# A change to a kernel

A Trainium2 kernel in raw Bass. Each change is traced through the code before it is run; then its result is given, and at the end why.

## The inputs

From the reference program:

~~~python
kernel_name = 'mk_gnn_preln_d4_gnn_r16_e0aee0'
~~~

The reference program's inputs, by name, type and shape:

~~~text
x: float32 [6250, 16]
src: int32 [206250]
dst: int32 [206250]
edge_attr_16: float32 [206250, 16]
edge_attr_6: float32 [206250, 6]
L0_gnn_W_gcn: float32 [16, 48]
L0_gnn_W1: float32 [48, 32]
L0_gnn_b1: float32 [32]
L0_gnn_W2: float32 [32, 16]
L0_gnn_b2: float32 [16]
L1_gnn_W1: float32 [6, 64]
L1_gnn_b1: float32 [64]
L1_gnn_W2: float32 [64, 256]
L1_gnn_b2: float32 [256]
L1_gnn_bias: float32 [16]
L1_gnn_gamma: float32 [16]
L1_gnn_beta: float32 [16]
L2_gnn_W1: float32 [64, 32]
L2_gnn_b1: float32 [64]
L2_gnn_W2: float32 [16, 64]
L2_gnn_b2: float32 [16]
L3_gnn_W_msg: float32 [16, 256]
L3_gnn_b_msg: float32 [256]
L3_gnn_W_attn: float32 [16, 256]
L3_gnn_b_attn: float32 [256]
~~~

## The kernel

This version passes the check below. Parts that the changes do not touch are left out, as marked.

~~~python
from contextlib import ExitStack
import concourse.bass as bass
from concourse import mybir
from concourse.alu_op_type import AluOpType as ALU
F32 = mybir.dt.float32
BF16 = mybir.dt.bfloat16
F16 = mybir.dt.float16
I32 = mybir.dt.int32
ACT = mybir.ActivationFunctionType
AX = mybir.AxisListType
P = 128
N = 6250
C = -(-N // P)
NP = C * P
E = 206250
L = -(-E // P)
D = 16
J = 26
NB = L // J
J3 = 13
NB3 = L // J3
T2 = 18
# ... lines 23 to 27 left out
NC = 7
NBLK = 8
GW = 4
NPIECE = 3
GP = 3
JP = J - GP * GW
assert NB * J == L and NB % 2 == 0 and NB3 * J3 == L and NB3 % 2 == 0
class Chain:
    def __init__(self, eng, sem):
        self.eng, self.sem, self.n, self.base = eng, sem, 0, 0
    def do(self, ins):
        ins.then_inc(self.sem, 1)
        self.n += 1
        return self.n
    def wait(self, n):
        self.eng.wait_ge(self.sem, self.base + n)
    def sync(self):
        self.eng.wait_ge(self.sem, self.base + self.n)
    def to(self, ins):
        self.do(ins)
        self.sync()
    def tell(self, sem):
        self.sync()
        self.eng.sem_inc(sem, 1)
    def loop(self, i, per):
        self.start, self.per, self.base = self.n, per, i * per
    def end(self, turns):
        assert self.n - self.start == self.per, (self.n - self.start, self.per)
        self.n, self.base = self.start + turns * self.per, 0
def gnn_kernel(nc, a, out):
# ... lines 58 to 60 left out
    def ps(name, shape, c, dt=F32):
        return c.enter_context(nc.psum_tensor(name, shape, dt))
    def sem(name, c=ctx):
# ... lines 64 to 70 stand in the diff
    run_max = dram("run_max", (P * L, S3 // 3))
    run_den = dram("run_den", (P * L, S3 // 3))
    run_num = dram("run_num", (P * L, S3 // 3))
    merged = dram("merged", (NP, T2))
    src_key = dram("src_key", (L, P), F16)
    src_blk8 = dram("src_blk8", (L, P), F16)
    with ctx:
        ident = sb("ident", [P, P])
# ... lines 79 to 84 left out
        agg = sb("agg", [P, C, D])
        tmp = sb("tmp", [P, C, D])
# ... lines 87 to 105 left out
        srci = sb("srci", [P, L], I32)
        pieces = sb("pieces", [P, NPIECE, NC * NBLK, D], BF16)
        key_of = sb("key_of", [P, NC])
        blk_of = sb("blk_of", [P, 1])
        pick = sb("pick", [P, D])
# ... lines 111 to 132 left out
                def _(e):
                    for s in used:
                        e.sem_clear(s)
            sems.close()
            used.clear()
        def block_cols(i, b):
            return bass.ds(i * (2 * J) + b * J, J)
# ... lines 140 to 150 left out
            def of(self, per, more):
                return self.k * per + more if self.i is None else self.i * (2 * per) + (self.k * per + more)
            def half(self, per, more):
                return self.k // 2 * per + more if self.i is None else self.i * per + (self.k // 2 * per + more)
            def cols(self, size=J, more=0):
                return bass.ds(self.of(size, more), size)
            def plus(self, d):
                return At(self.k + d, self.i)
        def walk(e, n, step, ch=None, per=0, head=0, tail=2):
# ... lines 160 to 170 left out
        def bank_free(k, banks, per):
            last = k - banks if k >= banks else max(q for q in range(per) if q % banks == k) - per
            return last + 1 + banks
        c, sbl, psl, seml = stage("prep")
        with c:
# ... lines 176 to 201 left out
            with nc.Block() as block:
# ... lines 203 to 325 left out
                def _(e):
# ... lines 327 to 333 left out
                    e.wait_ge(s_mm, NB + 2)
                    e.sem_inc(s_cnt, 1)
# ... lines 336 to 341 left out
                def _(e):
                    e.wait_ge(s_deg, 2)
                    e.activation(dinv[:, :], v1[:, :], ACT.Sqrt).then_inc(s_sqrt, 1)
# ... lines 345 to 357 stand in the diff
                        ch.to(e.tensor_tensor(h[:, :, :], tmp[:, :, :], tmp[:, :, :], ALU.mult))
                        ch.to(e.tensor_reduce(v2[:, :], h[:, :, :], AX.X, ALU.add))
                        ch.tell(s_var)
                        e.wait_ge(s_std, 1)
                        ch.to(e.reciprocal(v1[:, :], v1[:, :]))
                        ch.to(e.tensor_tensor(tmp[:, :, :], tmp[:, :, :], bc_f(v1), ALU.mult))
# ... lines 364 to 384 stand in the diff
                            e.wait_ge(s_row, 1)
                            for q in range(C):
                                e.indirect_dma_start(out=starts, out_offset=indices(first_edge, q), in_=row[:, q, :],
                                                     in_offset=None, bounds_check=P * L - 1,
                                                     oob_is_err=False).then_inc(s_begin, 16)
                            e.wait_ge(s_tab, 16)
                            e.indirect_dma_start(out=at_run[:, :], out_offset=None, in_=tab[2],
                                                 in_offset=indices(first_node, 0)).then_inc(s_at, 16)
                            e.wait_ge(s_begin, 16 * C)
                            e.wait_ge(s_at, 16)
                            e.indirect_dma_start(out=starts, out_offset=indices(run_start, 0), in_=at_run[:, :],
                                                 in_offset=None, bounds_check=P * L - 1,
                                                 oob_is_err=False).then_inc(s_at, 16)
# ... lines 398 to 403 stand in the diff
        s_turns = sem("turns")
        def turn_wait(e, s, value):
            e.wait_ge(s, value)
            e.sem_inc(s_turns, 1)
        def indices(idx, b):
            return bass.IndirectOffsetOnAxis(ap=idx[:, b:b + 1], axis=0)
        def scan_block(e, ch, cols, msg, run, before):
            for f in range(D):
                ch.do(e.tensor_tensor_scan(run[:, :, f], same[:, cols], msg[:, :, f], before[:, J - 1, f:f + 1],
                                           ALU.mult, ALU.add))
        def node_sums(k, last):
            c, sbl, psl, seml = stage(f"sums{k}")
# ... lines 416 to 426 left out
                    def _(e):
                        e.transpose(pa[0:D, 0:P], last, ident[:, :]).then_inc(s_t, 1)
                        e.wait_ge(s_sh, 1)
                        e.transpose(pb[:, 0:D], shifted[:, :], ident[0:D, 0:D]).then_inc(s_back, 1)
# ... lines 431 to 455 left out
                    def _(e):
                        e.wait_ge(s_cd, 16)
                        e.dma_start(more[:, :, :], by_node(corr[k])).then_inc(s_more, 16)
        norm_and_table(0)
        c, sbl, psl, seml = stage("gcn")
        with c:
# ... lines 462 to 477 left out
                seml(f"{n}0", f"{n}1") for n in ("rows", "got", "run", "st", "kept"))
            run_rows = runs[0].rearrange("(p l) f -> p l f", p=P)
            with nc.Block() as block:
                @block.sync
                def _(e):
                    def load_rows(at):
                        cols = bass.ds(at.of(J, JP), J - JP)
                        for t, rows in ((key, src_key), (blk, src_blk8)):
                            e.dma_start(t[at.b].rearrange("p g n -> p (g n)"),
                                        rows[cols, :].rearrange("l n -> (l n)")[None, :].to_broadcast([P, (J - JP) * P])
                                        ).then_inc(s_rows[at.b], 16)
# ... lines 489 to 512 left out
                def _(e):
# ... lines 514 to 518 left out
                    def chosen(at, g):
                        q = (at.b * GP + g) % 2
                        if g == 0:
                            e.wait_ge(s_rows[at.b], at.half(32, 32))
                        e.wait_ge(s_acc, at.of(GP, g + 1))
                        for n in range(NC):
                            hit = e.tensor_scalar(hot[q][:, n, :], key[at.b][:, g, :], key_of[:, n:n + 1], None, ALU.is_equal)
                        hit.then_inc(s_hot, 1)
                    def mask(at, g):
                        q = (at.b * GP + g) % 2
                        e.wait_ge(s_acc, at.of(GP, g + 3))
                        e.wait_ge(s_sel, at.of(GP, g + 1))
                        e.scalar_tensor_tensor(out=held[q][:, :], in0=blk[at.b][:, g, :], scalar=blk_of[:, 0:1],
                                               in1=pacc[q][:, :], op0=ALU.is_equal, op1=ALU.mult).then_inc(s_mask, 1)
# ... lines 533 to 557 stand in the diff
                    ch.do(e.tensor_scalar(v2[:, :], v2[:, :], 1e-5, None, ALU.max))
                    ch.tell(s_deg)
# ... lines 560 to 562 left out
                def _(e):
                    e.wait_ge(s_clear, 1)
                    e.sem_inc(s_mm, 2)
                    e.sem_inc(s_acc, 2)
                    e.sem_inc(s_sel, 2)
                    def summed(at, g):
                        q = (at.b * GP + g) % 2
                        turn_wait(e, s_hot, at.of(GP, g + 1))
# ... lines 571 to 577 left out
                        mm.then_inc(s_acc, 1)
                    def picked(at, g):
                        q = (at.b * GP + g) % 2
                        turn_wait(e, s_mask, at.of(GP, g + 3))
                        turn_wait(e, s_moved, at.of(GP, g + 1))
                        for j in range(GW):
                            mm = e.matmul(psel[q][:, j * D:(j + 1) * D], held[q][:, j * P:(j + 1) * P], pick[:, :],
                                          start=True, stop=True)
                        mm.then_inc(s_sel, 1)
                    def counted(at):
# ... lines 588 to 607 stand in the diff
                    def moved(at, g):
                        q = (at.b * GP + g) % 2
                        if g == 0 and at.k >= 2:
                            e.wait_ge(s_run[at.b], at.half(1, 0))
                        e.wait_ge(s_sel, at.of(GP, g + 3))
                        e.copy(got[at.b][:, JP + g * GW:JP + (g + 1) * GW, :].rearrange("p j f -> p (j f)"),
                               psel[q][:, 0:GW * D]).then_inc(s_moved, 1)
                    def low_digits(at, j0, j1):
                        for j in range(j0, j1):
                            if j == 0:
                                e.wait_ge(s_lo, at.of(1, 0))
                            e.activation(apart2[:, j, :], iota_f[:, :], ACT.Square, scale=-1.0,
                                         bias=src_lo[:, bass.ds(at.of(J, j), 1)]).then_inc(s_sq, 1)
                        if j1 == J:
                            e.wait_ge(s_sq, at.of(J, J))
                            e.wait_ge(s_mm, at.of(1, 1))
# ... lines 624 to 634 stand in the diff
                    e.activation(dis[:, :], v2[:, :], ACT.Sqrt).then_inc(s_sqrt, 1)
            banks.close()
            node_sums(0, run[1][:, J - 1, :])
        c, sbl, psl, seml = stage("gcn_nodes")
        with c:
            G = 7
            Wg, W1, b1 = sbl("Wg", [D, 48]), sbl("W1", [48, 32]), sbl("b1", [32, 1])
            W2 = sbl("W2", [33, D])
            part = [sbl(f"part{b}", [P, G, D]) for b in range(2)]
            aT, fT, uT = sbl("aT", [D, G * P]), sbl("fT", [48, G * P]), sbl("uT", [33, G * P])
            pt, pf, pu = ([psl(f"{n}{q}") for q in range(2)] for n in "tfu")
            po = psl("o")
            s_w, s_v, s_part, s_t, s_at, s_f, s_ft, s_u, s_ut, s_o, s_free = seml(
                "w", "v", "part", "t", "at", "f", "ft", "u", "ut", "o", "free")
            split = ((0, 4), (4, 7))
            with nc.Block() as block:
                @block.sync
                def _(e):
                    for t, n in ((Wg[:, :], "L0_gnn_W_gcn"), (W1[:, :], "L0_gnn_W1"),
                                 (b1[:, :], "L0_gnn_b1"), (W2[0:32, :], "L0_gnn_W2"), (W2[32:33, :], "L0_gnn_b2")):
                        e.dma_start(t, a[n]).then_inc(s_w, 16)
# ... lines 656 to 681 left out
                def _(e):
                    e.wait_ge(s_w, 80)
                    with e.Fori(0, C // G) as i:
# ... lines 685 to 698 left out
                        for g in range(G):
                            mm = e.matmul(po[:, g * D:(g + 1) * D], uT[:, g * P:(g + 1) * P], W2[:, :],
                                          start=True, stop=True)
                        mm.then_inc(s_o, 1)
                @block.scalar
                def _(e):
                    e.wait_ge(s_w, 80)
                    with e.Fori(0, C // G) as i:
                        for q, (lo, hi) in enumerate(split):
                            e.wait_ge(s_u, i * 2 + (q + 1))
                            e.activation(uT[0:32, lo * P:hi * P], pu[q][0:32, 0:(hi - lo) * P], ACT.Relu,
                                         bias=b1[:, 0:1]).then_inc(s_ut, 1)
        renew_semaphores()
# ... lines 712 to 848 stand in the diff
        with c:
            bias, gamma, beta = (sbl(n, [P, D]) for n in ("bias", "gamma", "beta"))
            part, mean, std = (sbl(n, [P, D]) for n in ("part", "mean", "std"))
            pm, pv = psl("m"), psl("v")
            s_w, s_v, s_p, s_m, s_std = seml("w", "v", "p", "m", "std")
            def bc_n(t):
                return t[:, None, :].to_broadcast([P, C, D])
            with nc.Block() as block:
                @block.sync
                def _(e):
                    for t, n in ((bias, "bias"), (gamma, "gamma"), (beta, "beta")):
                        e.dma_start(t[:, :], a[f"L1_gnn_{n}"].to_broadcast([P, D])).then_inc(s_w, 16)
                @block.tensor
                def _(e):
                    for k, t in enumerate((pm, pv)):
                        e.wait_ge(s_p, k + 1)
                        e.matmul(t[:, 0:D], ones[:, :], part[:, :], start=True, stop=True).then_inc(s_m, 1)
                @block.scalar
                def _(e):
                    e.wait_ge(s_m, 2)
                    e.activation(std[:, :], pv[:, 0:D], ACT.Sqrt, bias=eps[:, 0:1], scale=1.0 / N).then_inc(s_std, 1)
# ... lines 870 to 896 left out
        c, sbl, psl, seml = stage("sheaf")
        H2 = 64
        JH = J // 2
        NW = 4
        with c:
# ... lines 902 to 928 left out
                seml(f"{n}0", f"{n}1") for n in ("idx", "begun", "got_a", "got_b", "run", "st", "kept"))
# ... lines 930 to 934 left out
            JA = 2 * parts[0][1]
# ... lines 936 to 997 left out
                    def hidden(at, g):
                        q = (at.b * NG + g) % 2
                        turn_wait(e, s_gTc, at.of(NG, g + 3))
                        turn_wait(e, s_zc, at.of(NG, g + 1))
                        e.matmul(pz[q][:, 0:2 * P], Wz[:, :], gT[q][:, :], start=True, stop=True).then_inc(s_z, 1)
# ... lines 1003 to 1129 left out
                    def high_digits(at, half):
                        hi = src_hi[:, bass.ds(at.of(J, half * JH), JH)]
                        ch.do(e.tensor_tensor(hot_hi[half][:, :, :], iota_f[:, None, 0:C].to_broadcast([P, JH, C]),
                                              hi[:, :, None].to_broadcast([P, JH, C]), ALU.is_equal))
# ... lines 1134 to 1230 left out
        c, sbl, psl, seml = stage("attn")
        CH = D * D
        TAKES = {"act": (1, 3, 5), "dve": (0, 2, 4, 6, 7, 8, 9, 10, 11, 12)}
        BANKS = {"act": 1, "dve": 3}
# ... lines 1235 to 1237 left out
        with c:
# ... lines 1239 to 1255 left out
            s_idx, s_ef, s_got, s_sc = (seml(f"{n}0", f"{n}1") for n in ("idx", "ef", "got", "sc"))
# ... lines 1257 to 1294 left out
                    def gather(at):
                        turn_wait(e, s_idx[at.b], at.half(16, 16))
                        for j in range(J3):
                            e.indirect_dma_start(out=got[at.b][:, j, :], out_offset=None, in_=tab[3],
                                                 in_offset=indices(idx[at.b], j)).then_inc(s_got[at.b], 16)
# ... lines 1300 to 1453 left out
            G = 7
# ... lines 1455 to 1463 left out
            with nc.Block() as block:
# ... lines 1465 to 1489 left out
                def _(e):
                    e.wait_ge(s_put, 16)
                    e.dma_start(more[:, :, :], by_node(merged)).then_inc(s_more, 16)
                    e.wait_ge(s_more, 16)
# ... lines 1494 to 1502 left out
                def _(e):
# ... lines 1504 to 1550 left out
                    for k in range(C // G):
# ... lines 1552 to 1557 left out
                        e.sem_inc(s_done, 1)
# ... lines 1559 to 1563 left out
                    ch.to(e.tensor_tensor(x[:, :, :], x[:, :, :], agg[:, :, :], ALU.add))
        c, sbl, psl, seml = stage("store")
        s_out, = seml("out")
        with nc.Block() as block:
            @block.sync
# ... lines 1569 to 1575 stand in the diff
def kernel(**inputs):
    import numpy as np
    import concourse.bacc as bacc
    from concourse.bass_utils import run_bass_kernel_spmd
    got = {k: np.asarray(v) for k, v in inputs.items()}
# ... lines 1581 to 1584 left out
    src = np.concatenate([got["src"], np.full(pad, NP - 1, np.int32)])
    dst = np.concatenate([[-1], got["dst"], np.full(pad, NP - 1), [-1]]).astype(np.int32)
    nodes = np.concatenate([got["x"], np.zeros((NP - N, D), np.float32)])
    arrays = {
        "x": np.ascontiguousarray(nodes.reshape(C, P, D).transpose(1, 0, 2)),
        "src": src.reshape(P, L),
        "srcT": np.ascontiguousarray(src.reshape(P, L).T).reshape(P, L),
        "dst": np.stack([dst[p * L:p * L + L + 2] for p in range(P)]),
        "ef16": edges(got["edge_attr_16"]),
        "ef6": edges(got["edge_attr_6"]),
# ... lines 1595 to 1600 stand in the diff
    nc = bacc.Bacc("TRN2", target_bir_lowering=False, num_devices=1)
    a = {k: nc.dram_tensor(f"in_{k}", v.shape, mybir.dt.from_np(v.dtype), kind="ExternalInput").ap()
         for k, v in arrays.items()}
# ... lines 1604 to 1608 left out
~~~

## The check

Each version is built for the chip and then run in the instruction-level simulator with its race detector on. The run must end, and the outputs must be finite and agree with the reference within bounds. A version can fail by a data race, a semaphore race, a deadlock, NaN or inf, wrong values, a read of memory that it has not written, or a refusal by the build. The simulator fills memory that was never written with NaN and refuses most reads of bytes that still belong to an earlier tile.

## Change 1, to the kernel above

~~~diff
--- before.py
+++ after.py
@@ -64,7 +64,7 @@
         return c.enter_context(nc.semaphore(name))
     def dram(name, shape, dt=F32):
         return nc.dram_tensor(name, shape, dt, kind="Internal").ap()
-    tab = [dram(f"tab{k}", (NP, T2 if k == 2 else D)) for k in range(4)]
+    tab = [dram(f"tab{k}", (NP, (D, 2 * D, T2, D)[k])) for k in range(4)]
     runs = [dram(f"runs{k}", (P * L, D)) for k in range(3)]
     corr = [dram(f"corr{k}", (NP, D)) for k in range(3)]
     starts = dram("starts", (P * L, T2))
@@ -345,13 +345,22 @@
         def norm_and_table(k):
             c, sbl, psl, seml = stage(f"norm{k}")
             with c:
-                row = sbl("row", [P, C, T2]) if k == 2 else tmp if k == 0 else h
+                row = sbl("row", [P, C, T2 if k == 2 else 2 * D]) if k in (1, 2) else tmp if k == 0 else h
                 s_v, s_var, s_std, s_row, s_tab, s_begin, s_at = seml("v", "var", "std", "row", "tab", "begin", "at")
                 at_run = sbl("at_run", [P, T2])
+                if k == 1:
+                    NT = -(-C // NBLK)
+                    wide_b2 = sbl("wide_b2", [P, NBLK, D])
+                    hT = sbl("hT", [P, NT, P])
+                    pT, pB = [psl(f"turn{q}") for q in range(2)], [psl(f"times{q}") for q in range(2)]
+                    s_w, s_zero, s_h, s_t, s_hT, s_b = seml("w", "zero", "h", "t", "hT", "b")
                 with nc.Block() as block:
                     @block.vector
                     def _(e):
                         ch = Chain(e, s_v)
+                        if k == 1:
+                            ch.do(e.memset(wide_b2[:, :, :], 0.0))
+                            ch.tell(s_zero)
                         ch.to(e.tensor_reduce(v1[:, :], x[:, :, :], AX.X, ALU.add))
                         ch.to(e.tensor_scalar(v1[:, :], v1[:, :], 1.0 / D, None, ALU.mult))
                         ch.to(e.tensor_tensor(tmp[:, :, :], x[:, :, :], bc_f(v1), ALU.subtract))
@@ -364,21 +373,58 @@
                         ch.to(e.tensor_scalar(h[:, :, :], tmp[:, :, :], 0.0, None, ALU.max))
                         if k == 0:
                             ch.do(e.tensor_tensor(row[:, :, :], h[:, :, :], bc_f(dinv), ALU.mult))
+                        if k == 1:
+                            e.sem_inc(s_h, 1)
+                            ch.do(e.tensor_copy(row[:, :, 0:D], h[:, :, :]))
                         if k == 2:
                             ch.do(e.tensor_copy(row[:, :, 0:D], h[:, :, :]))
                             ch.do(e.tensor_copy(row[:, :, D:D + 1], dis[:, :, None]))
                             ch.do(e.memset(row[:, :, D + 1:T2], 1.0))
-                        ch.tell(s_row)
-                        if k == 0:
-                            ch.to(e.tensor_copy(pieces[:, 0, 0:C, :], row[:, :, :]))
-                            ch.to(e.tensor_tensor(agg[:, :, :], row[:, :, :], pieces[:, 0, 0:C, :], ALU.subtract))
+                        if k != 1:
+                            ch.tell(s_row)
+                        if k in (0, 1):
+                            whole = row if k == 0 else h
+                            ch.to(e.tensor_copy(pieces[:, 0, 0:C, :], whole[:, :, :]))
+                            ch.to(e.tensor_tensor(agg[:, :, :], whole[:, :, :], pieces[:, 0, 0:C, :], ALU.subtract))
                             ch.to(e.tensor_copy(pieces[:, 1, 0:C, :], agg[:, :, :]))
                             ch.to(e.tensor_tensor(agg[:, :, :], agg[:, :, :], pieces[:, 1, 0:C, :], ALU.subtract))
                             ch.to(e.tensor_copy(pieces[:, 2, 0:C, :], agg[:, :, :]))
+                        if k == 1:
+                            for q in range(2):
+                                e.wait_ge(s_b, q + 1)
+                                n0, n1 = q * 4 * NBLK, min(C, (q + 1) * 4 * NBLK)
+                                ch.do(e.tensor_copy(row[:, n0:n1, D:], pB[q][:, 0:(n1 - n0) * D].rearrange(
+                                    "p (c f) -> p c f", f=D)))
+                            ch.tell(s_row)
                     @block.scalar
                     def _(e):
                         e.wait_ge(s_var, 1)
                         e.activation(v1[:, :], v2[:, :], ACT.Sqrt, bias=eps[:, 0:1], scale=1.0 / D).then_inc(s_std, 1)
+                        if k == 1:
+                            for q in range(2):
+                                e.wait_ge(s_t, q + 1)
+                                n0, n1 = q * 4, min(NT, (q + 1) * 4)
+                                e.copy(hT[:, n0:n1, :].rearrange("p n m -> p (n m)"),
+                                       pT[q][:, 0:(n1 - n0) * P]).then_inc(s_hT, 1)
+                    if k == 1:
+                        @block.tensor
+                        def _(e):
+                            e.wait_ge(s_h, 1)
+                            for q in range(2):
+                                for n in range(q * 4, min(NT, (q + 1) * 4)):
+                                    n0, n1 = n * NBLK, min(C, (n + 1) * NBLK)
+                                    mm = e.transpose(pT[q][0:(n1 - n0) * D, n % 4 * P:(n % 4 + 1) * P],
+                                                     h[:, n0:n1, :].rearrange("p c f -> p (c f)"), ident[:, :])
+                                mm.then_inc(s_t, 1)
+                            e.wait_ge(s_w, 16 * NBLK)
+                            for q in range(2):
+                                e.wait_ge(s_hT, q + 1)
+                                for n in range(q * 4, min(NT, (q + 1) * 4)):
+                                    c = min(C, (n + 1) * NBLK) - n * NBLK
+                                    mm = e.matmul(pB[q][:, n % 4 * P:n % 4 * P + c * D], hT[0:c * D, n, :],
+                                                  wide_b2[0:c * D, 0:c, :].rearrange("p b f -> p (b f)"),
+                                                  start=True, stop=True)
+                                mm.then_inc(s_b, 1)
                     if k == 2:
                         @block.gpsimd
                         def _(e):
@@ -398,6 +444,11 @@
                             e.wait_ge(s_at, 32)
                     @block.sync
                     def _(e):
+                        if k == 1:
+                            e.wait_ge(s_zero, 1)
+                            for b in range(NBLK):
+                                e.dma_start(wide_b2[b * D:(b + 1) * D, b, :],
+                                            a["L1_gnn_b2"].rearrange("k (i o) -> (k i) o", i=D)).then_inc(s_w, 16)
                         e.wait_ge(s_row, 1)
                         e.dma_start(by_node(tab[k]), row[:, :, :]).then_inc(s_tab, 16)
                         e.wait_ge(s_tab, 16)
@@ -533,25 +584,28 @@
                     def high_digits(at):
                         e.wait_ge(s_mm, at.of(1, 1))
                         one_hot(e, digits[at.b][:, :, P:], src_hi, at.cols(), C).then_inc(s_hi, 1)
-                    def by_matmul(at, between=()):
-                        for g in range(GP + 1):
-                            if g < GP:
-                                chosen(at, g)
-                            for make in between[g:g + 1]:
-                                make()
-                            if g >= 1:
-                                mask(at, g - 1)
+                    def ahead(at, g):
+                        mask(at, g)
+                        nxt, g = (at, g + 2) if g + 2 < GP else (at.plus(1), g + 2 - GP)
+                        if nxt.k < NB:
+                            chosen(nxt, g)
                     def step(at):
-                        if at.k < NB - 1:
-                            by_matmul(at.plus(1), [lambda: high_digits(at)])
-                        else:
-                            high_digits(at)
+                        more = at.k < NB - 1
+                        if more:
+                            for g in range(GP - 1):
+                                ahead(at.plus(1), g)
                         e.wait_ge(s_got[at.b], at.half(16 * JP, 16 * JP))
                         e.wait_ge(s_moved, at.of(GP, GP + 2))
                         e.wait_ge(s_kept[at.b], at.half(1, 1))
                         scan_block(e, ch, at.cols(), got[at.b], run[at.b], run[1 - at.b])
                         ch.tell(s_run[at.b])
-                    by_matmul(At(0))
+                        if more:
+                            ahead(at.plus(1), GP - 1)
+                        high_digits(at)
+                    for g in range(2):
+                        chosen(At(0), g)
+                    for g in range(GP):
+                        ahead(At(0), g)
                     walk(e, NB, step, ch, D)
                     e.wait_ge(s_mm, NB + 2)
                     ch.to(e.tensor_tensor(v2[:, :], cnt_d[:, :], pcnt[:, 0:C], ALU.add))
@@ -588,20 +642,23 @@
                         turn_wait(e, s_hi, at.of(1, 1))
                         turn_wait(e, s_lo, at.of(1, 1))
                         count(e, pcnt, digits[at.b]).then_inc(s_mm, 1)
-                    def by_matmul(at):
-                        summed(at, 0)
-                        for g in range(1, GP):
-                            summed(at, g)
-                            picked(at, g - 1)
                     def step(at):
+                        nxt = at.plus(1)
                         if at.k < NB - 1:
-                            by_matmul(at.plus(1))
-                        counted(at)
+                            summed(nxt, 0)
+                        picked(at, GP - 1)
                         if at.k < NB - 1:
-                            picked(at.plus(1), GP - 1)
-                    by_matmul(At(0))
-                    picked(At(0), GP - 1)
-                    walk(e, NB, step)
+                            for g in range(1, GP):
+                                summed(nxt, g)
+                                picked(nxt, g - 1)
+                        if at.k > 0:
+                            counted(at.plus(-1))
+                    summed(At(0), 0)
+                    for g in range(1, GP):
+                        summed(At(0), g)
+                        picked(At(0), g - 1)
+                    walk(e, NB, step, head=2)
+                    counted(At(NB - 1))
                 @block.scalar
                 def _(e):
                     e.sem_inc(s_moved, 2)
@@ -624,11 +681,12 @@
                             e.activation(digits[at.b][:, :, 0:P], apart2[:, :, :], ACT.Relu, scale=-1.0,
                                          bias=ones[:, 0:1]).then_inc(s_lo, 1)
                     def step(at):
+                        moved(at, GP - 1)
                         for g in range(GP):
                             low_digits(at, J * g // GP, J * (g + 1) // GP)
-                            if at.k < NB - 1:
+                            if at.k < NB - 1 and g < GP - 1:
                                 moved(at.plus(1), g)
-                    for g in range(GP):
+                    for g in range(GP - 1):
                         moved(At(0), g)
                     walk(e, NB, step, head=2)
                     e.wait_ge(s_deg, 1)
@@ -712,137 +770,255 @@
         norm_and_table(1)
         c, sbl, psl, seml = stage("nnconv")
         H1 = 64
-        QT = 8
-        WT = J * P // QT
+        JJ = J // 2
+        QT = 4
+        WT = JJ * P // QT
+        GN = 2
+        JN = J - GN * GW
+        NG = -(-J // 4)
         with c:
-            W1, W2 = sbl("W1", [7, H1]), sbl("W2", [P, 256])
-            idx = [sbl(f"idx{b}", [P, J], I32) for b in range(2)]
-            got = [sbl(f"got{b}", [P, J, D]) for b in range(2)]
-            ef = [sbl(f"ef{b}", [7, J, P]) for b in range(2)]
-            tT = [sbl(f"tT{b}", [P, J * P]) for b in range(2)]
-            prod = [sbl(f"prod{q}", [P, 2, D, D]) for q in range(3)]
+            W1, W2 = sbl("W1", [H1, H1]), sbl("W2", [P, 256])
+            idx = [sbl(f"idx{b}", [P, JN], I32) for b in range(2)]
+            got = [sbl(f"got{b}", [P, J, 2 * D]) for b in range(2)]
+            ef = [sbl(f"ef{b}", [H1, JJ, P]) for b in range(2)]
+            tT = [sbl(f"tT{b}", [P, JJ * P]) for b in range(2)]
+            prod = [sbl(f"prod{q}", [P, 4, D, D]) for q in range(3)]
             msg = [sbl(f"msg{b}", [P, J, D]) for b in range(2)]
             run = [sbl(f"run{b}", [P, J, D]) for b in range(2)]
-            pt = [psl(f"t{q}") for q in range(2)]
-            BK = 4
+            key = [sbl(f"key{b}", [P, GN, GW * P], F16) for b in range(2)]
+            blk = [sbl(f"blk{b}", [P, GN, GW * P], F16) for b in range(2)]
+            hot = [sbl(f"hot{q}", [P, NC, GW * P], BF16) for q in range(2)]
+            held = [sbl(f"held{q}", [P, GW * P]) for q in range(2)]
+            pick2 = sbl("pick2", [P, 2 * D])
             banks = ExitStack()
-            pw = [ps(f"nnconv_w{q}", [P, 512], banks) for q in range(BK)]
-            s_v, s_w, s_one, s_t, s_relu, s_edge, s_msg = seml("v", "w", "one", "t", "relu", "edge", "msg")
-            s_idx, s_ef, s_got, s_run, s_st, s_kept = (seml(f"{n}0", f"{n}1") for n in ("idx", "ef", "got", "run", "st", "kept"))
+            pt = [ps(f"nnconv_t{q}", [P, 512], banks) for q in range(2)]
+            pacc = ps("nnconv_acc", [P, 512], banks)
+            psel = ps("nnconv_sel", [P, 512], banks)
+            pw = [ps(f"nnconv_w{q}", [P, 1024], banks) for q in range(2)]
+            s_v, s_w, s_one, s_relu, s_msg, s_hot, s_acc, s_mask, s_sel, s_moved, s_idx = seml(
+                "v", "w", "one", "relu", "msg", "hot", "acc", "mask", "sel", "moved", "idx")
+            s_t, s_edge = (seml(f"{n}_even", f"{n}_odd") for n in ("t", "edge"))
+            s_ef, s_rows, s_got, s_run, s_st, s_kept = (
+                seml(f"{n}0", f"{n}1") for n in ("ef", "rows", "got", "run", "st", "kept"))
             run_rows = runs[1].rearrange("(p l) f -> p l f", p=P)
-            JJ = J // 2
+            lane = (slice(0, 6), slice(32, 38))
             with nc.Block() as block:
                 @block.sync
                 def _(e):
                     e.wait_ge(s_one, 1)
-                    for t, n in ((W1[0:6, :], "L1_gnn_W1"), (W1[6:7, :], "L1_gnn_b1"),
-                                 (W2[0:H1, :], "L1_gnn_W2"), (W2[H1:H1 + 1, :], "L1_gnn_b2")):
-                        e.dma_start(t, a[n]).then_inc(s_w, 16)
-                    def load_idx(at):
-                        e.dma_start(idx[at.b][:, :], a["src"][:, at.cols()]).then_inc(s_idx[at.b], 16)
+                    for r0 in (0, 32):
+                        e.dma_start(W1[r0:r0 + 6, :], a["L1_gnn_W1"]).then_inc(s_w, 16)
+                        e.dma_start(W1[r0 + 6:r0 + 7, :], a["L1_gnn_b1"]).then_inc(s_w, 16)
+                    for half in range(2):
+                        e.dma_start(W2[half * H1:(half + 1) * H1, :], a["L1_W2_oi"]).then_inc(s_w, 16)
+                    for b in range(NBLK):
+                        e.dma_start(pick2[b * D:(b + 1) * D, D:],
+                                    a["L1_gnn_b2"].rearrange("k (i o) -> (k i) o", i=D)).then_inc(s_w, 16)
                     def load_ef(at):
-                        e.dma_start(ef[at.b][0:6, :, :], a["ef6"][:, at.cols(), :]).then_inc(s_ef[at.b], 16)
+                        cols = a["ef6"][:, at.cols(), :].rearrange("k (j t) p -> k t j p", t=2)
+                        for t in range(2):
+                            e.dma_start(ef[at.b][lane[t], :, :], cols[:, t, :, :]).then_inc(s_ef[at.b], 16)
+                    def load_rows(at):
+                        cols = bass.ds(at.of(J, JN), J - JN)
+                        for t, rows in ((key, src_key), (blk, src_blk8)):
+                            e.dma_start(t[at.b].rearrange("p g n -> p (g n)"),
+                                        rows[cols, :].rearrange("l n -> (l n)")[None, :].to_broadcast([P, (J - JN) * P])
+                                        ).then_inc(s_rows[at.b], 16)
                     def step(at):
+                        if at.k < NB - 2:
+                            turn_wait(e, s_mask, at.of(GN, GN + 1))
+                            load_rows(at.plus(2))
                         if at.k < NB - 3:
-                            turn_wait(e, s_t, at.of(QT, 2 * QT))
+                            turn_wait(e, s_t[1], at.of(QT, 2 * QT))
                             load_ef(at.plus(3))
                         e.wait_ge(s_run[at.b], at.half(1, 1))
                         e.dma_start(run_rows[:, at.cols(), :], run[at.b][:, :, :]).then_inc(s_st[at.b], 16)
-                        if at.k < NB - 2:
-                            load_idx(at.plus(2))
                         e.wait_ge(s_st[at.b], at.half(16, 16))
                         e.sem_inc(s_kept[at.b], 1)
                     for b in range(2):
-                        load_idx(At(b))
+                        load_rows(At(b))
                         load_ef(At(b))
                         e.sem_inc(s_kept[b], 1)
-                    e.wait_ge(s_t, QT)
+                    e.wait_ge(s_t[1], QT)
+                    e.wait_ge(s_t[0], QT)
                     load_ef(At(2))
                     walk(e, NB, step, head=2, tail=4)
                 @block.gpsimd
                 def _(e):
-                    with e.Fori(0, NB // 2) as i:
-                        for b in range(2):
-                            turn_wait(e, s_idx[b], i * 16 + 16)
-                            for j in range(J):
-                                e.indirect_dma_start(out=got[b][:, j, :], out_offset=None, in_=tab[1],
-                                                     in_offset=indices(idx[b], j)).then_inc(s_got[b], 16)
+                    def gather(at):
+                        if at.k >= 2:
+                            e.wait_ge(s_run[at.b], at.half(1, 0))
+                        e.tensor_copy(idx[at.b][:, :], srci[:, bass.ds(at.of(J, 0), JN)]).then_inc(s_idx, 1)
+                        turn_wait(e, s_idx, at.of(1, 1))
+                        for j in range(JN):
+                            e.indirect_dma_start(out=got[at.b][:, j, :], out_offset=None, in_=tab[1],
+                                                 in_offset=indices(idx[at.b], j)).then_inc(s_got[at.b], 16)
+                    walk(e, NB, gather, head=2)
                 @block.tensor
                 def _(e):
-                    e.wait_ge(s_w, 64)
+                    e.wait_ge(s_w, 16 * (6 + NBLK))
+                    e.sem_inc(s_acc, 2)
+                    e.sem_inc(s_sel, 2)
                     def hidden(at, q):
                         if q == 0:
-                            turn_wait(e, s_ef[at.b], at.half(16, 16))
-                        turn_wait(e, s_relu, at.of(QT, q + 1))
-                        e.matmul(pt[q % 2][0:H1, 0:WT], W1[:, :],
-                                 ef[at.b].rearrange("k j p -> k (j p)")[:, q * WT:(q + 1) * WT],
-                                 start=True, stop=True).then_inc(s_t, 1)
+                            turn_wait(e, s_ef[at.b], at.half(32, 32))
+                        turn_wait(e, s_relu, at.of(2 * QT, 2 * q + 2))
+                        for t, r0 in enumerate((0, 32)):
+                            e.matmul(pt[t][t * H1:(t + 1) * H1, 0:WT], W1[r0:r0 + 7, :],
+                                     ef[at.b].rearrange("k j p -> k (j p)")[r0:r0 + 7, q * WT:(q + 1) * WT],
+                                     start=True, stop=True).then_inc(s_t[t], 1)
                     def matrices(at, g):
-                        k = at.b * JJ + g
                         if g == 0:
-                            turn_wait(e, s_relu, at.of(QT, QT + 2))
-                        turn_wait(e, s_msg, at.plus(-at.b).of(JJ, bank_free(k, BK, 2 * JJ)))
-                        for j in range(2):
-                            mm = e.matmul(pw[k % BK][:, j * 256:(j + 1) * 256],
-                                          tT[at.b][:, (2 * g + j) * P:(2 * g + j + 1) * P], W2[:, :],
+                            turn_wait(e, s_relu, at.of(2 * QT, 2 * QT + 2))
+                        turn_wait(e, s_msg, at.of(NG, g + 1))
+                        to = pw[(at.b * NG + g) % 2]
+                        for j in range(2 * g, min(2 * g + 2, JJ)):
+                            mm = [e.matmul(to[:, t * 512 + (j - 2 * g) * 256:t * 512 + (j - 2 * g + 1) * 256],
+                                           tT[at.b][t * H1:(t + 1) * H1, j * P:(j + 1) * P], W2[t * H1:(t + 1) * H1, :],
+                                           start=True, stop=True) for t in range(2)]
+                        for t in range(2):
+                            mm[t].then_inc(s_edge[t], 1)
+                    def summed(at, g):
+                        q = (at.b * GN + g) % 2
+                        turn_wait(e, s_hot, at.of(GN, g + 1))
+                        turn_wait(e, s_mask, at.of(GN, g + 1))
+                        for n in range(NC):
+                            for part in range(NPIECE):
+                                mm = e.matmul(pacc[:, :],
+                                              pieces[:, part, n * NBLK:(n + 1) * NBLK, :].rearrange("p b f -> p (b f)"),
+                                              hot[q][:, n, :], start=n + part == 0,
+                                              stop=n == NC - 1 and part == NPIECE - 1)
+                        mm.then_inc(s_acc, 1)
+                    def picked(at, g):
+                        q = (at.b * GN + g) % 2
+                        turn_wait(e, s_mask, at.of(GN, g + 2))
+                        turn_wait(e, s_moved, at.of(GN, g + 1))
+                        for j in range(GW):
+                            at_col = q * GW * 2 * D + j * 2 * D
+                            mm = e.matmul(psel[:, at_col:at_col + 2 * D], held[q][:, j * P:(j + 1) * P], pick2[:, :],
                                           start=True, stop=True)
-                        mm.then_inc(s_edge, 1)
+                        mm.then_inc(s_sel, 1)
                     def step(at):
-                        for g in range(JJ):
+                        nxt = at.plus(1)
+                        more = at.k < NB - 1
+                        for g in range(NG):
                             matrices(at, g)
-                            if at.k < NB - 1 and g < QT:
-                                hidden(at.plus(1), g)
+                            if not more:
+                                continue
+                            if g in (1, 4):
+                                summed(nxt, g // 3)
+                            if g in (2, 5):
+                                picked(nxt, g // 3)
+                            if g in (0, 2, 3, 5):
+                                hidden(nxt, (0, 2, 3, 5).index(g))
                     for q in range(QT):
                         hidden(At(0), q)
+                    for g in range(GN):
+                        summed(At(0), g)
+                        picked(At(0), g)
                     walk(e, NB, step)
                 @block.scalar
                 def _(e):
                     e.wait_ge(s_one, 1)
                     e.sem_inc(s_relu, 2)
-                    with e.Fori(0, NB // 2) as i:
-                        for b in range(2):
-                            for q in range(QT):
-                                e.wait_ge(s_t, i * (2 * QT) + (b * QT + q + 1))
-                                e.activation(tT[b][0:H1, q * WT:(q + 1) * WT], pt[q % 2][0:H1, 0:WT],
-                                             ACT.Relu).then_inc(s_relu, 1)
+                    e.sem_inc(s_moved, 2)
+                    def moved(at, g):
+                        q = (at.b * GN + g) % 2
+                        if g == 0 and at.k >= 2:
+                            e.wait_ge(s_run[at.b], at.half(1, 0))
+                        e.wait_ge(s_sel, at.of(GN, g + 3))
+                        e.copy(got[at.b][:, JN + g * GW:JN + (g + 1) * GW, :].rearrange("p j f -> p (j f)"),
+                               psel[:, q * GW * 2 * D:(q + 1) * GW * 2 * D]).then_inc(s_moved, 1)
+                    def rectified(at, q):
+                        for t in range(2):
+                            e.wait_ge(s_t[t], at.of(QT, q + 1))
+                            e.activation(tT[at.b][t * H1:(t + 1) * H1, q * WT:(q + 1) * WT],
+                                         pt[t][t * H1:(t + 1) * H1, 0:WT], ACT.Relu).then_inc(s_relu, 1)
+                    def step(at):
+                        for q in range(QT):
+                            rectified(at, q)
+                            if q == 1:
+                                moved(at, 0)
+                        moved(at, 1)
+                    for q in range(QT):
+                        rectified(At(0), q)
+                    for g in range(GN):
+                        moved(At(0), g)
+                    step(At(1))
+                    step(At(2))
+                    with e.Fori(0, (NB - 4) // 2) as i:
+                        for k in (3, 4):
+                            step(At(k, i))
+                    step(At(NB - 1))
                 @block.vector
                 def _(e):
                     ch = Chain(e, s_v)
-                    ch.do(e.memset(W2[:, :], 0.0))
+                    ch.do(e.memset(W1[:, :], 0.0))
+                    ch.do(e.tensor_copy(pick2[:, 0:D], pick[:, :]))
                     for b in range(2):
                         ch.do(e.memset(ef[b][:, :, :], 1.0))
-                        ch.do(e.memset(tT[b][H1:, :], 0.0))
-                    ch.sync()
-                    for b in range(2):
-                        ch.do(e.memset(tT[b][H1:H1 + 1, :], 1.0))
                     ch.do(e.memset(run[1][:, J - 1, :], 0.0))
                     ch.sync()
                     e.sem_inc(s_one, 1)
-                    e.sem_inc(s_msg, BK)
-                    with e.Fori(0, NB // 2) as i:
-                        ch.loop(i, 2 * (D + JJ))
-                        for b in range(2):
-                            e.wait_ge(s_got[b], i * (16 * J) + 16 * J)
-                            e.wait_ge(s_kept[b], i + 1)
-                            added = []
-                            for g in range(JJ + 1):
-                                if g < JJ:
-                                    e.wait_ge(s_edge, i * (2 * JJ) + (b * JJ + g + 1))
-                                    if g >= 3:
-                                        ch.wait(added[g - 3])
-                                    e.tensor_tensor(prod[g % 3][:, :, :, :],
-                                                    pw[(b * JJ + g) % BK][:, :].rearrange("p (j i o) -> p j i o", j=2, i=D),
-                                                    got[b][:, 2 * g:2 * g + 2, :][:, :, :, None].to_broadcast([P, 2, D, D]),
-                                                    ALU.mult).then_inc(s_msg, 1)
-                                if g >= 1:
-                                    e.wait_ge(s_msg, i * (2 * JJ) + (b * JJ + g + BK))
-                                    added.append(ch.do(e.tensor_reduce(
-                                        msg[b][:, 2 * g - 2:2 * g, :],
-                                        prod[(g - 1) % 3][:, :, :, :].rearrange("p j i o -> p j o i"), AX.X, ALU.add)))
-                            ch.sync()
-                            scan_block(e, ch, block_cols(i, b), msg[b], run[b], run[1 - b])
-                            ch.tell(s_run[b])
-                    ch.end(NB // 2)
+                    e.sem_inc(s_msg, 2)
+                    e.sem_inc(s_mask, 1)
+                    def chosen(at, g):
+                        q = (at.b * GN + g) % 2
+                        if g == 0:
+                            e.wait_ge(s_rows[at.b], at.half(32, 32))
+                        e.wait_ge(s_acc, at.of(GN, g + 1))
+                        for n in range(NC):
+                            hit = e.tensor_scalar(hot[q][:, n, :], key[at.b][:, g, :], key_of[:, n:n + 1], None, ALU.is_equal)
+                        hit.then_inc(s_hot, 1)
+                    def mask(at, g):
+                        q = (at.b * GN + g) % 2
+                        e.wait_ge(s_acc, at.of(GN, g + 3))
+                        e.wait_ge(s_sel, at.of(GN, g + 1))
+                        e.scalar_tensor_tensor(out=held[q][:, :], in0=blk[at.b][:, g, :], scalar=blk_of[:, 0:1],
+                                               in1=pacc[:, :], op0=ALU.is_equal, op1=ALU.mult).then_inc(s_mask, 1)
+                    def ahead(at, g):
+                        mask(at, g)
+                        if at.k < NB - 1:
+                            chosen(at.plus(1), g)
+                    def times(at, g):
+                        q = (at.b * NG + g) % 2
+                        n = min(4 * g + 4, J) - 4 * g
+                        for t in range(2):
+                            e.wait_ge(s_edge[t], at.of(NG, g + 1))
+                        if g == 0:
+                            e.wait_ge(s_got[at.b], at.half(16 * JN, 16 * JN))
+                            e.wait_ge(s_moved, at.of(GN, GN + 2))
+                        w = pw[q].rearrange("p (t c o i) -> p c t o i", t=2, c=2, o=D)[:, 0:n // 2]
+                        hs = got[at.b][:, 4 * g:4 * g + n, 0:D].rearrange("p (c t) i -> p c t i", t=2)
+                        e.tensor_tensor(prod[g % 3][:, 0:n, :, :].rearrange("p (c t) o i -> p c t o i", t=2), w,
+                                        hs[:, :, :, None, :].to_broadcast([P, n // 2, 2, D, D]),
+                                        ALU.mult).then_inc(s_msg, 1)
+                    def total(at, g):
+                        n = min(4 * g + 4, J) - 4 * g
+                        e.wait_ge(s_msg, at.of(NG, g + 3))
+                        return ch.do(e.tensor_reduce(msg[at.b][:, 4 * g:4 * g + n, :], prod[g % 3][:, 0:n, :, :], AX.X, ALU.add))
+                    def step(at):
+                        more = at.k < NB - 1
+                        e.wait_ge(s_kept[at.b], at.half(1, 1))
+                        added = []
+                        for g in range(NG + 1):
+                            if g < NG:
+                                if g >= 3:
+                                    ch.wait(added[g - 3])
+                                times(at, g)
+                            if g >= 1:
+                                added.append(total(at, g - 1))
+                            if more and g in (2, 5):
+                                ahead(at.plus(1), g // 3)
+                        ch.sync()
+                        ch.to(e.tensor_tensor(msg[at.b][:, :, :], msg[at.b][:, :, :], got[at.b][:, :, D:], ALU.add))
+                        scan_block(e, ch, at.cols(), msg[at.b], run[at.b], run[1 - at.b])
+                        ch.tell(s_run[at.b])
+                    for g in range(GN):
+                        chosen(At(0), g)
+                    for g in range(GN):
+                        ahead(At(0), g)
+                    walk(e, NB, step, ch, D + NG + 1)
             banks.close()
             node_sums(1, run[1][:, J - 1, :])
         c, sbl, psl, seml = stage("bn")
@@ -1569,7 +1745,7 @@
             def _(e):
                 e.dma_start(out, x[:, :, :]).then_inc(s_out, 16)
                 e.wait_ge(s_out, 16)
-_WEIGHTS = ["L0_gnn_W_gcn", "L0_gnn_W1", "L0_gnn_W2", "L1_gnn_W1", "L1_gnn_W2", "L3_gnn_W_msg", "L3_gnn_W_attn"]
+_WEIGHTS = ["L0_gnn_W_gcn", "L0_gnn_W1", "L0_gnn_W2", "L1_gnn_W1", "L3_gnn_W_msg", "L3_gnn_W_attn"]
 _COLUMNS = ["L0_gnn_b1"]
 _ROWS = ["L0_gnn_b2", "L1_gnn_b1", "L1_gnn_b2", "L1_gnn_bias", "L1_gnn_gamma", "L1_gnn_beta", "L2_gnn_b1",
          "L2_gnn_b2", "L3_gnn_b_msg", "L3_gnn_b_attn"]
@@ -1595,6 +1771,7 @@
         "L2_W1T": np.ascontiguousarray(got["L2_gnn_W1"].T),
         "L2_W2T": np.ascontiguousarray(got["L2_gnn_W2"].T),
     }
+    arrays["L1_W2_oi"] = np.ascontiguousarray(got["L1_gnn_W2"].reshape(64, D, D).transpose(0, 2, 1)).reshape(64, D * D)
     arrays.update({k: got[k] for k in _WEIGHTS})
     arrays.update({k: got[k].reshape(-1, 1) for k in _COLUMNS})
     arrays.update({k: got[k].reshape(1, -1) for k in _ROWS})
~~~

### Trace

1. Hunks in order.
- `tab[1]` becomes (NP, 32).
- norm(1) gains `row` [P,49,32], `wide_b2`, `hT` [P,7,128], banks `pT[0..1]`, `pB[0..1]`, and semaphores w, zero, h, t, hT, b. It also refills `pieces` from `h`.
- gcn vector, tensor and scalar loops are reordered around s_hot, s_acc, s_mask, s_sel, s_moved, s_mm.
- nnconv is rewritten: `ef`/`tT` in two lanes, `got` 32 wide, one-hot selection for 8 of 26 columns, single banks `pacc` and `psel`, two-bank `pw` pairs.
- The host adds `L1_W2_oi` and drops `L1_gnn_W2`.

2. Constants. L=1612, NB=62, C=49, JP=14, JN=18, JJ=13, WT=416, NG=7, NT=7.

3. norm(1) arithmetic. Transposes n=0..3 fill `pT[0]`; n=4..6 fill `pT[1]`. `pB[1]` receives columns 0:128, 128:256, 256:272, and the vector copy reads (49-32)*16=272, so all of it is written. `wide_b2` is zeroed before `s_zero`, then eight DMAs reach 128, which equals `16 * NBLK`. `h` is synced by `ch.to` before `e.sem_inc(s_h, 1)`. The local `c` in the tensor body shadows only there.

4. Does the scalar copy read unwritten PSUM? For n=6, `pT[q][0:(n1 - n0) * D, ...]` writes 16 partitions, while `pT[q][:, 0:(n1 - n0) * P]` reads 128 partitions of columns 256:384. Partitions 16..127 there hold whatever an earlier stage left. The matmul takes `hT[0:c * D, n, :]` with c*D=16, so the leftovers never enter a result. gcn has already run over PSUM, but its bank placement is left out. This stays a secondary risk.

5. gcn vector order, with G=3k+g: c0 c1 m0 c2 m1 c3 m2 c4, then step k: m(3k+3) c(3k+5) m(3k+4) c(3k+6), scan, m(3k+5) c(3k+7), high digits. Tensor: S0 S1 P0 S2 P1, then S3 P2 S4 P3 S5 P4. At k=0, m3 needs S3 (c3, m1) and P1; m4 needs P2, which needs m2 and moved0. The scan needs s_moved 5, that is moved(0,2), issued first in scalar step 0. No cycle appears. A middle trip keeps the same offsets. At k=60 `chosen(62,0)` is skipped by `nxt.k < NB`.

6. Counts. Step k runs `counted(k-1)`, so steps 1..61 cover 0..60 and the trailing call covers 61; s_mm reaches 64 = NB+2. Digits of step k wait for s_mm k+1, hence count k-2, which sits in tensor step k-1. Closed.

7. Is `chosen(k+2,0)` before scan k a deadlock on `s_rows`? It depends on whether the gcn sync step loads rows before waiting for `s_run[k]`; those lines are left out. No verdict rests on it.

8. nnconv setup. W1 has 4 DMAs, W2 has 2, `pick2` has 8: 14*16 matches the tensor wait. `ef` rows 6 and 38 keep 1.0 from the memset. PSUM: 2+1+1+4=8 banks. The row tiles at 0/32 write separate `pt` banks, and those at 0/64 write separate banks of `pw`. The Trainium skill's PSUM page warns of row tiles sharing a bank; these do not.

9. Operands of `times`. `w` reduces to c, t, (o i); `hs` to (c t), o, i; the output is contiguous. Each fits three free dimensions once merged, with one PSUM input. At g=6, n=2 and only c=0 is read, columns 0:256 of each bank, which are written. The product is o-major and `L1_W2_oi` matches it.

10. Loop counts. `total` adds 7, the bias add 1, the scan 16: `D + NG + 1`=24. Scalar covers 0, 1, 2, then 29 trips for 3..60, then 61. `pw` wait 7k+g+1 with 2 seeded requires the times two groups back. Gather k waits for scan k-2 before reusing `idx` and `got`. The sync step loads rows k+2 first, on s_mask 2k+3, so vector's early `chosen(k+2,0)` is fed.

11. `pacc` is one bank. `summed` waits s_mask ≥ G+1 with one seeded, hence mask G-1 has finished its read. Closed by `turn_wait(e, s_mask, at.of(GN, g + 1))`.

12. `psel` is also one bank, halves at columns 0 and 128. Is tensor's P(G) ordered behind scalar's moved(G-1)? `turn_wait(e, s_moved, at.of(GN, g + 1))` asks G+1 with two seeded, so only moved(G-2). In the prologue P1 asks s_moved ≥ 2, already met by the seed, while moved(0,0) may be reading columns 0:128.

13. Could other waits close it? For g=0, P(k+1,0) follows matrices(k,2), which needs times(k,0), which waits for moved(k,1): ordered. For g=1, P(k+1,1) follows matrices(k,5) (times(k,3)) and mask(k+1,1) (S(k+1,1), P(k+1,0) at most). hidden(k+1,2) waits only for rectified q=1, which precedes moved(k+1,0) on the scalar queue. The first wait implying moved(k+1,0) is hidden(k+1,3), issued after P(k+1,1). Nothing orders the pair.

14. Consequence. A TensorE write and a ScalarE read, all 128 partitions, same 2 KiB bank, unordered. The same page states such pairs collide even on disjoint columns and must be guarded by bank and quadrant. Bytes are disjoint and 21 long matmuls of `summed` usually stand between, so values would be right in most timings; a bank-level detector objects.

15. Weighing. The `psel` conflict recurs in every block and the prologue, but depends on the detector judging by bank. The unwritten `pT[1]` partitions come earlier but are harmless in value. The hidden gcn sync order is not charged. The most likely failure is a PSUM bank conflict on `psel`, with a clean pass close behind.

Verdict before the run: it fails with a data race (chance of passing: 47 in 100).

### Result

The version read memory that it had not written, or went out of bounds.

~~~text
RuntimeError: Attempt to read data for psum tensor norm1_turn1 (id: 20) accessed memory that's potentially conflicting with
  - gcn_acc0 (line 62, 
~~~

## Trying a fix

Step 4 found it: `norm1_turn1` is `pT[1]`, whose partitions 16 to 127 are unwritten for n=6. The cut message places line 62 with `gcn_acc0`, whose bytes they remain. The checker refuses the read itself. The repair copies that tile's 16 rows separately and counts both copies.

~~~diff
--- before.py
+++ after.py
@@ -405,6 +405,11 @@
                                 e.wait_ge(s_t, q + 1)
                                 n0, n1 = q * 4, min(NT, (q + 1) * 4)
-                                e.copy(hT[:, n0:n1, :].rearrange("p n m -> p (n m)"),
-                                       pT[q][:, 0:(n1 - n0) * P]).then_inc(s_hT, 1)
+                                full = min(n1, C // NBLK)
+                                e.copy(hT[:, n0:full, :].rearrange("p n m -> p (n m)"),
+                                       pT[q][:, 0:(full - n0) * P]).then_inc(s_hT, 1)
+                                if full < n1:
+                                    rest = (C - full * NBLK) * D
+                                    e.copy(hT[0:rest, full, :],
+                                           pT[q][0:rest, (full - n0) * P:(n1 - n0) * P]).then_inc(s_hT, 1)
                     if k == 1:
                         @block.tensor
@@ -419,5 +424,5 @@
                             e.wait_ge(s_w, 16 * NBLK)
                             for q in range(2):
-                                e.wait_ge(s_hT, q + 1)
+                                e.wait_ge(s_hT, 2 * q + 1)
                                 for n in range(q * 4, min(NT, (q + 1) * 4)):
                                     c = min(C, (n + 1) * NBLK) - n * NBLK
~~~

The copies now read partitions 0:128 of columns 0:256 and partitions 0:16 of columns 256:384 in `pT[1]`, exactly what the transposes write. The three increments of `s_hT` meet the waits for 1 and 3. The run may now reach nnconv, where `psel` shares one bank between a TensorE write and a ScalarE read of disjoint columns. A bank-level detector would object there; a byte-level one would not. A pass is somewhat more likely. Chance of passing: 66 in 100.

The patched version failed with a data race.

~~~text
PsumBankConflict: PSUM bank conflict (core 0): PE WRITE(nnconv_sel) and the earlier Activation READ(nnconv_sel) both use PSUM bank 3, partitions 0-31, and nothing orders them: the earlier instruction is Activation instruction #1890 and engine PE is only synchronized with Activation instructions through #1887. Two engines may not access one 2048-byte PSUM bank within the same 32-partition quadrant at the same time, reads included and whether or not their bytes overlap (here partitions 0-127 on Activation and 0-127 on PE): the bank is one single-ported RAM per partition and the hardware does not arbitrate. On trn2 the NEFF runs to completion and NRT reports TRAINIUM_NC_ERROR_TYPE_PSUM_COLLISION (NRT_EXEC_COMPLETED_WITH_ERR, code 1004), a colliding read can return corrupted data and a colliding Activation or DVE write is mostly dropped; measured for every pairing of a PE write, an Activation read or write and a DVE read or write in one block, clean across quadrants and across banks. Order the two with a semaphore wait, or put them on different banks. (neuron-cc's scheduler fences such p
~~~

### A second try, on top of the first

The first fault is gone; one it hid shows, which steps 12 to 14 found. The message, cut at its end, names a PE write to `nnconv_sel` in bank 3, unordered with Activation read #1890; PE has observed only through #1887. Both cover all 128 partitions. The change placed both halves in one bank but waited with `turn_wait(e, s_moved, at.of(GN, g + 1))`. With 2 seeded and G = 2k+g, reaching G+1 proves only G-1 copies, so for g=1 moved(G-1) may still read while picked(G) writes the other half. A repair must demand G copies, hence a count of G+2. A second bank would not fit: step 10 counts all eight in use. The sibling `pacc` already waits this way, with one seeded; `pt` and `pw` waits cover their previous readers.

~~~diff
--- before.py
+++ after.py
@@ -898,5 +898,5 @@
                         q = (at.b * GN + g) % 2
                         turn_wait(e, s_mask, at.of(GN, g + 2))
-                        turn_wait(e, s_moved, at.of(GN, g + 1))
+                        turn_wait(e, s_moved, at.of(GN, g + 2))
                         for j in range(GW):
                             at_col = q * GW * 2 * D + j * 2 * D
~~~

Each `picked` now follows the preceding `moved`, and each `moved` already waits for its own `picked`, so `psel` alternates. The new risk is deadlock. At g=5, picked(k+1,1) needs moved(k+1,0), which needs rectified q=1, fed by hidden issued at g=2, plus picked(k+1,0) and scan k-1. All precede it, and the prologue is likewise ordered. Later steady-state races or value errors remain possible but none appears in the printed waits. Chance of passing: 82 in 100.

The patched version passed the check.

The run confirms both patches: the narrow copy lets the check get past norm1, and the count of G+2 orders `picked` behind the preceding `moved`, which cures the collision. No chip ran the patched version. The second cause says "step 10 counts all eight in use"; the bank count is in step 8.

## Why change 1 failed

Two rules decide the case. The first is the stated check: most reads of bytes still belonging to an earlier tile are refused, whoever uses the data. Before the change norm1 had no transposes and no evacuating copy, so nothing there could read a partly written tile. On a chip this read alone would not change the result, because the stale values reach only rows of `hT` that the matmul leaves out. The first patch therefore satisfies the check and mends no wrong value; the second removes a fault that a chip can meet.

The second is the Trainium skill's PSUM page: a TensorE write and a ScalarE read in one bank and quadrant at the same time collide even on disjoint bytes, so waits must guard by bank and quadrant. The gcn stage alternates `psel[q]`, where a count of G+1 protects the tile used two groups back. Nnconv uses that count with halves of a single tile, so the previous group's copy counts as well. On a chip a run with a collision goes to its end and returns an error status, and the colliding read can return wrong data.

The trace in hindsight. Step 4 tested the read by its effect on values. That the leftovers "never enter a result" is true, but the check refuses the read itself, so "This stays a secondary risk" was wrong. Step 15 repeated the slip with "harmless in value" and ranked a later fault above a read that happens on every schedule, in an earlier stage. Bank placement of gcn did not matter to the verdict: unwritten or foreign, either is refused.

Steps 12 and 13 hold, and the second run bears them out: it reported the `psel` pair as unordered once the first fault was mended. Step 14 also named the rule, but its "values would be right in most timings" does not make the pair safe, and step 15's doubt about how the detector judges is settled: it goes by bank and quadrant. The verdict's data race was real and stood second in line, behind a fault that the trace had already written down.

To carry over. When a change packs blocks into a PSUM tile and the last block is narrower in partitions, compare the partitions each transpose writes with those the evacuating copy reads. Under this check an unwritten partition fails at the read, even if no later instruction uses the value. When two alternating tiles become halves of one bank on the same quadrants, recount each wait between two engines for one buffer instead of two.
